# A change to a kernel

A Trainium2 kernel in Tile. Each change is traced through the code before it is run; then its result is given, and at the end why.

## The inputs

From the reference program:

~~~python
kernel_name = 'mk_sandwich_d1_jaxref_r4_25b501'
~~~

The reference program's inputs, by name, type and shape:

~~~text
L0_attn_hidden_states: float32 [16, 512, 256]
L0_attn_Wq: float32 [256, 256]
L0_attn_bq: float32 [256]
L0_attn_Wk: float32 [256, 256]
L0_attn_bk: float32 [256]
L0_attn_Wv: float32 [256, 256]
L0_attn_bv: float32 [256]
L0_ffn_ln_gamma: float32 [256]
L0_ffn_ln_beta: float32 [256]
L0_ffn_abel_w: float32 [256, 256]
L0_ffn_abel_b: float32 [256]
L0_ffn_moe_gate_w: float32 [256, 8]
L0_ffn_moe_gate_b: float32 [8]
L0_ffn_ew1: float32 [8, 256, 512]
L0_ffn_eb1: float32 [8, 512]
L0_ffn_ew2: float32 [8, 512, 256]
L0_ffn_eb2: float32 [8, 256]
L0_ffn_gens: float32 [3, 256, 256]
L0_ffn_gc_w: float32 [512, 1]
L0_ffn_gc_b: float32 [1]
~~~

## The kernel

This version passes the check below. Parts that the changes do not touch are left out, as marked.

~~~python
from contextlib import ExitStack
import concourse.bass as bass
import concourse.tile as tile
from concourse import bass_isa, mybir
from concourse._compat import with_exitstack
# ... lines 6 to 11 stand in the diff
PSUM = bass.MemoryType.PSUM
P = 128
B, S, D = 16, 512, 256
# ... lines 15 to 20 stand in the diff
HALVINGS = 2
MOST_HALVINGS = 100
BIG = 2.0**96
FAR = 2.0**80
ORDER = [1, 2, 0, 7, 3, 4, 5, 6]
MEET = [[(0, 320)], [(0, 512)], [(64, 448)], [(128, 256), (320, 512)]]
MET = [sum(hi - lo for lo, hi in runs) for runs in MEET]
RUNS = [(0, 0, 1, 2), (1, 0, 0, 1), (1, 64, 7, 1), (2, 0, 3, 2), (3, 0, 5, 2)]
@with_exitstack
# ... lines 30 to 53 stand in the diff
        ga = rp.tile([P, NROT, 2, D], F32, name="ga")
        nc.sync.dma_start(ga, a["gens"].rearrange("g (k p) c -> p g k c", p=P))
        gt = rp.tile([P, NROT, 2, D], F32, name="gt")
# ... lines 57 to 64 stand in the diff
            nc.vector.tensor_copy(eye[:, k, k * P : (k + 1) * P], ident)
        rows = rp.tile([P, NROT, 2], F32, name="rows")
        nc.vector.tensor_reduce(rows, ga, AX.X, ALU.add, apply_absolute_value=True)
        rowmax = rp.tile([P, NROT], F32, name="rowmax")
        nc.vector.tensor_reduce(rowmax, rows, AX.X, ALU.max)
        norm = rp.tile([P, NROT], F32, name="norm")
        nc.gpsimd.partition_all_reduce(norm, rowmax, P, bass_isa.ReduceOp.max)
        expo = rp.tile([P, NROT], I32, name="expo")
        nc.vector.tensor_scalar(
            expo, norm.bitcast(I32), 23, None, ALU.logical_shift_right
        )
        more = rp.tile([P, NROT], I32, name="more")
        nc.vector.tensor_scalar(more, expo, -126.0 - HALVINGS, 0.0, ALU.add, ALU.max)
        nc.vector.tensor_scalar(more, more, float(MOST_HALVINGS), None, ALU.min)
        nc.vector.tensor_scalar(expo, more, -1.0, 127.0 - HALVINGS, ALU.mult, ALU.add)
        scale = rp.tile([P, NROT], I32, name="scale")
        nc.vector.tensor_scalar(scale, expo, 23, None, ALU.logical_shift_left)
        scale = scale.bitcast(F32)
        xx = rp.tile([P, NROT, 2, D], F32, name="xx")
        xt = rp.tile([P, NROT, 2, D], F32, name="xt")
        def product(ps, lhs_t, rhs):
            for m in range(2):
                for k in range(2):
                    nc.tensor.matmul(
                        ps[:, m, :],
                        lhs_t[:, k, m * P : (m + 1) * P],
                        rhs[:, k, :],
                        start=k == 0,
                        stop=k == 1,
                    )
        for g in range(NROT):
            nc.vector.tensor_scalar(ga[:, g], ga[:, g], scale[:, g : g + 1], None, ALU.mult)
            nc.vector.tensor_scalar(gt[:, g], gt[:, g], scale[:, g : g + 1], None, ALU.mult)
            nc.vector.scalar_tensor_tensor(
                xx[:, g], ga[:, g], 1.0 / TAYLOR, eye, ALU.mult, ALU.add
            )
        for n in range(TAYLOR - 1, 0, -1):
            for g in range(NROT):
                ps = rps.tile([P, 2, D], F32, tag="a", name="horner")
                product(ps, gt[:, g], xx[:, g])
                nc.vector.scalar_tensor_tensor(
                    xx[:, g], ps, 1.0 / n, eye, ALU.mult, ALU.add
                )
        for g in range(NROT):
            ps = rps.tile([P, 2, D], F32, tag="b", name="flip")
            for k in range(2):
                for m in range(2):
                    nc.tensor.transpose(
                        ps[:, m, k * P : (k + 1) * P], xx[:, g, k, m * P : (m + 1) * P], ident
                    )
            nc.vector.tensor_copy(xt[:, g], ps)
        def square(g):
            ps = rps.tile([P, 2, D], F32, tag="a", name="sq")
            product(ps, xt[:, g], xx[:, g])
            ps_t = rps.tile([P, 2, D], F32, tag="b", name="sq_t")
            product(ps_t, xx[:, g], xt[:, g])
            nc.vector.tensor_copy(xx[:, g], ps)
            nc.scalar.copy(xt[:, g], ps_t)
        for _ in range(HALVINGS):
            for g in range(NROT):
                square(g)
        for g in range(NROT):
            times = nc.values_load(more[0:1, g : g + 1], min_val=0, max_val=MOST_HALVINGS)
            with tc.For_i(0, times, 1):
                square(g)
        ps = rps.tile([P, 2, D], F32, tag="a", name="r12")
        product(ps, xt[:, 1], xx[:, 2])
        nc.vector.tensor_copy(xx[:, 1], ps)
        ps = rps.tile([P, 2, D], F32, tag="a", name="r012")
        product(ps, xt[:, 0], xx[:, 1])
        nc.vector.tensor_copy(rot, ps)
# ... lines 136 to 142 stand in the diff
            st = pool.tile([P, 6], F32, tag="st", name="st")
            nc.vector.bn_stats(st, src(c))
            nc.vector.bn_aggr(mv[:, c, :], st)
        rs = pool.tile([P, 4], F32, tag="rs", name="rs")
        nc.vector.tensor_scalar(rs[:, :n], mv[:, :n, 1], EPS, None, ALU.add)
        nc.gpsimd.tensor_tensor(rs[:, :n], rs[:, :n], neghalf[:, :n], ALU.pow)
        return mv, rs
    def normed(dst, src, mv, rs, c):
        nc.vector.tensor_scalar(
            dst, src, mv[:, c, 0:1], rs[:, c : c + 1], ALU.subtract, ALU.mult
        )
    def flipped(pool, src, k):
        ps = pool.tile([P, 4, P], F32, tag="m", name="flip")
        for c in range(4):
            nc.tensor.transpose(ps[:, c, :], src[:, c, k * P : (k + 1) * P], ident)
        return ps.rearrange("p c t -> p (c t)")
    def met(c):
        at = 0
        for lo, hi in MEET[c]:
            yield slice(lo, hi), slice(at, at + hi - lo)
            at += hi - lo
    def attention(lowered):
        att = ctx.enter_context(ExitStack())
# ... lines 166 to 175 stand in the diff
            nc.scalar.dma_start(t, a[name].rearrange("(k p) c -> p k c", p=P))
            return t
        def const(name, shape, src):
            t = one.tile(shape, F32, name=name)
            nc.scalar.dma_start(t, src)
            return t
        wq, wk, wv = weight("wq", NG * P), weight("wk", NG * P), weight("wv", D)
        bq, bk = const("bq", [P, NG], a["bq"]), const("bk", [P, NG], a["bk"])
        bv = const("bv", [P, D], a["bv"].partition_broadcast(P))
        row_q, row_k = const("row_q", [P, S], a["row_q"]), const("row_k", [P, S], a["row_k"])
        vals = []
        for i in range(2):
            v = one.tile([P, 4, H, 32], F32, name=f"vals{i}")
            nc.gpsimd.memset(v, 0.0)
            nc.gpsimd.memset(v[:, :, :, HD : HD + 1], 1.0)
            vals.append(v)
        tops = []
        for i in range(3 if lowered else 0):
            t = one.tile([P, 4, P], F32, name=f"tops{i}")
            nc.gpsimd.memset(t, 0.0)
# ... lines 196 to 207 stand in the diff
            for i, (kept, w, bias, row) in enumerate(((qs, wq, bq, row_q), (ks, wk, bk, row_k))):
                for g in range(NG):
                    ps = ps_m.tile([P, S], F32, tag="m", name="proj")
                    for k in range(2):
                        nc.tensor.matmul(
                            ps,
                            w[:, k, g * P : (g + 1) * P],
                            ht[:, k, :],
                            start=k == 0,
                            stop=k == 1,
                        )
                    t = qk.tile([P, S], F32, tag="qk"[i], name="qk")
                    own = bias[:, g : g + 1]
                    if i == 1 and not lowered:
                        first = small.tile([P, 1], F32, name="first")
                        nc.vector.tensor_tensor(first, ps[:, 0:1], own, ALU.add)
                        nc.vector.tensor_tensor(first, own, first, ALU.subtract)
                        own = first
                    nc.vector.scalar_tensor_tensor(t, ps, own, row, ALU.add, ALU.add)
                    kept[b, g] = t
            for c in range(4):
                ps = ps_m.tile([P, D], F32, tag="m", name="projv")
                for k in range(2):
                    nc.tensor.matmul(
                        ps,
                        ht[:, k, c * P : (c + 1) * P],
                        wv[:, k, :],
                        start=k == 0,
                        stop=k == 1,
                    )
                nc.vector.tensor_tensor(
                    vals[b % 2][:, c, :, 0:HD],
                    ps.rearrange("p (h d) -> p h d", d=HD),
                    bv.rearrange("p (h d) -> p h d", d=HD),
                    ALU.add,
                )
        def largest(b, g):
            q, k = qs[b, g], ks[b, g]
            top = tops[(b * NG + g) % 3]
            for c in range(4):
                for two_heads in range(2):
                    ps = ps_s.tile([P, 2, S], F32, tag="s", name="score")
# ... lines 250 to 260 left out
                    nc.vector.tensor_reduce(
                        top[:, c, at : at + 33 : 32], ps[:, :, : MET[c]], AX.X, ALU.max
                    )
            nc.vector.tensor_tensor(q, q, flipped(ps_m, top, 0), ALU.add)
        def attend(b, g):
            q, k, v = qs[b, g], ks[b, g], vals[b % 2]
            po = ps_o.tile([P, S], F32, tag="o", name="att")
            order = (1, 2, 0, 3)
            def scores(c):
                got = []
                for two_heads in range(2):
                    ps = ps_s.tile([P, 2, S], F32, tag="s", name="score")
# ... lines 273 to 282 left out
                    pr = pp.tile([P, 2, S], F32, tag="p", name="prob")
                    nc.scalar.activation(
                        pr[:, :, : MET[c]], ps[:, :, : MET[c]], AF.Exp, scale=HD**-0.5
                    )
                    got.append(pr)
# ... lines 288 to 293 left out
                            v[:, c, 4 * g + t, :],
                            got[t // 2][:, t % 2, at],
                            start=c == order[0],
                            stop=c == order[-1] and at.stop == MET[c],
                        )
            before = None
            for c in order:
                got = scores(c)
                if before is not None:
                    weigh(*before)
                before = (c, got)
            weigh(*before)
            if g == 0:
                outs[b] = two.tile([P, NG, S], F32, tag="outs", name="outs")
            nc.scalar.copy(outs[b][:, g, :], po)
            del qs[b, g], ks[b, g]
        def close(b):
            o = outs.pop(b)
            ctxs = two.tile([P, 4, D], F32, name="ctxs")
            for c in range(4):
                ps = ps_m.tile([P, H, 32], F32, tag="m", name="back")
                for g in range(NG):
                    nc.tensor.transpose(
                        ps[:, 4 * g : 4 * g + 4, :].rearrange("p t d -> p (t d)"),
                        o[:, g, c * P : (c + 1) * P],
                        ident,
                    )
                rec = (
                    small.tile([P, H], F32, name="rec") if lowered else sums[:, 4 * b + c, :]
                )
                nc.vector.reciprocal(rec, ps[:, :, HD])
                nc.vector.tensor_tensor(
                    ctxs[:, c, :].rearrange("p (h d) -> p h d", d=HD),
                    ps[:, :, 0:HD],
                    rec.unsqueeze(2).to_broadcast([P, H, HD]),
                    ALU.mult,
                )
# ... lines 331 to 350 stand in the diff
            nc.vector.tensor_scalar(fine, flat, 1 / FAR, None, ALU.is_ge)
            nc.vector.scalar_tensor_tensor(fine, flat, FAR, fine, ALU.is_le, ALU.mult)
            least = one.tile([P, 1], F32, name="least")
            nc.vector.tensor_reduce(least, fine, AX.X, ALU.min)
            nc.vector.tensor_scalar(least, least, 0.5, None, ALU.is_lt)
            most = one.tile([P, 1], F32, name="most")
            nc.gpsimd.partition_all_reduce(most, least, P, bass_isa.ReduceOp.max)
            nc.vector.tensor_copy(left, most)
        att.close()
# ... lines 360 to 398 stand in the diff
                        nc.tensor.matmul(
                            ps[:, j, :],
                            w2t[:, k, m * P : (m + 1) * P],
                            rot[:, k, :],
# ... lines 403 to 565 stand in the diff
    t = f["L0_attn_hidden_states"].dtype
    def heads_apart(w):
        w = w.reshape(*w.shape[:-1], NG, 4, HD)
        wide = np.zeros((*w.shape[:-1], 32), t)
        wide[..., :HD] = w
        return wide.reshape(*w.shape[:-3], NG * P)
    block = np.repeat(ORDER, BLK)
    row_q, row_k = np.zeros((4, 32, S), t), np.zeros((4, 32, S), t)
    row_k[:, HD] = -1.0
    for n in range(8):
        meets = {0, 7, n} | ({n - 1, n + 1} & set(range(8)))
        met = np.isin(block, list(range(8) if n in (0, 7) else meets))
        row_q[:, HD + 1 + n] = block == n
        row_k[:, HD + 1 + n] = np.where(met, 0.0, -BIG)
    lower = np.broadcast_to(np.tril(np.ones((E, E), t), -1).reshape(-1), (P, 4, E * E))
    def cols(v):
        return v.reshape(-1, P).T
    got = {
        "x": f["L0_attn_hidden_states"],
        "wq": heads_apart(f["L0_attn_Wq"].T),
        "wk": heads_apart(f["L0_attn_Wk"].T),
        "wv": f["L0_attn_Wv"].T,
        "bq": cols(heads_apart(f["L0_attn_bq"])),
        "bk": cols(heads_apart(f["L0_attn_bk"])),
        "bv": f["L0_attn_bv"],
        "row_q": row_q.reshape(P, S),
        "row_k": row_k.reshape(P, S),
        "gamma": cols(f["L0_ffn_ln_gamma"]),
# ... lines 594 to 601 stand in the diff
        "gens_t": f["L0_ffn_gens"].transpose(0, 2, 1),
        "gcw": f["L0_ffn_gc_w"].reshape(-1),
        "gcb": f["L0_ffn_gc_b"],
        "lower": lower,
    }
    return {n: np.ascontiguousarray(v) for n, v in got.items()}
def kernel(**inputs):
    import concourse.bacc as bacc
    from concourse.bass_utils import run_bass_kernel_spmd
    nc = bacc.Bacc("TRN2", target_bir_lowering=False, num_devices=1)
    arrays, args = {}, {}
    for name, v in _laid_out(inputs).items():
        arrays[f"in_{name}"] = v
        args[name] = nc.dram_tensor(
            f"in_{name}", v.shape, mybir.dt.from_np(v.dtype), kind="ExternalInput"
        ).ap()
    out = nc.dram_tensor("out_x", (B, S, D), F32, kind="ExternalOutput").ap()
    with tile.TileContext(nc) as tc:
        kernel_body(tc, args, out)
    return run_bass_kernel_spmd(nc, [arrays], core_ids=[0]).results[0]["out_x"]
~~~

## The check

Each version is built for the chip and then run in the instruction-level simulator with its race detector on. The run must end, and the outputs must be finite and agree with the reference within bounds. A version can fail by a data race, a semaphore race, a deadlock, NaN or inf, wrong values, a read of memory that it has not written, or a refusal by the build. The simulator fills memory that was never written with NaN and refuses most reads of bytes that still belong to an earlier tile. Tile gives a tile its slot at its first write; tiles of one tag take their slots in the order in which the code first writes them, while other ready work may be reordered; a deadlock over slots is found when the kernel is built.

## Change 1, to the kernel above

~~~diff
--- before.py
+++ after.py
@@ -6,6 +6,7 @@
 from concourse.masks import make_identity
 F32 = mybir.dt.float32
 I32 = mybir.dt.int32
+BF16 = mybir.dt.bfloat16
 AF = mybir.ActivationFunctionType
 ALU = mybir.AluOpType
 AX = mybir.AxisListType
@@ -15,6 +16,10 @@
 H, HD, BLK = 16, 16, 64
 NG = H // 4
 E, HID = 8, 512
+G = 256
+PAGES = 2 * B * S // G + E - 1
+ROW = D + 3
+NOWHERE = 1 << 20
 NROT = 3
 EPS = 1e-5
 TAYLOR = 12
@@ -30,24 +35,25 @@
 def kernel_body(ctx: ExitStack, tc: tile.TileContext, a: dict, out: bass.AP):
     nc = tc.nc
     x = a["x"]
+    ENG = mybir.EngineType
     keep = ctx.enter_context(tc.tile_pool(name="keep", bufs=1))
     ident = keep.tile([P, P], F32, name="ident")
     make_identity(nc, ident)
     neghalf = keep.tile([P, 4], F32, name="neghalf")
     nc.gpsimd.memset(neghalf, -0.5)
-    def loaded(name, shape, src, engine=None):
-        t = keep.tile(shape, F32, name=name)
-        (engine or nc.scalar).dma_start(t, src)
-        return t
-    def place(b, store=False):
+    rot = keep.tile([P, 2, D], F32, name="rot")
+    left = keep.tile([P, 1], I32, name="left")
+    dram = ctx.enter_context(tc.tile_pool(name="dram", bufs=1, space=bass.MemoryType.DRAM))
+    slots_d = dram.tile([PAGES * G, ROW], F32, name="slots_d")
+    made_d = dram.tile([2 * B * S, D], F32, name="made_d")
+    x1_d = dram.tile([B, P, 4, D], F32, name="x1_d")
+    lin_d = dram.tile([B, P, 4, D], F32, name="lin_d")
+    eb2r_d = dram.tile([E, D], F32, name="eb2r_d")
+    def place(b, t, store=False):
         for c, p0, blk, n in RUNS:
-            here = xall[p0 : p0 + n * BLK, 4 * b + c, :]
+            here = t[p0 : p0 + n * BLK, c, :]
             there = (out if store else x)[b, blk * BLK : (blk + n) * BLK, :]
             nc.sync.dma_start(*((there, here) if store else (here, there)))
-    xall = keep.tile([P, 4 * B, D], F32, name="xall")
-    rot = keep.tile([P, 2, D], F32, name="rot")
-    eb2r = keep.tile([E, D], F32, name="eb2r")
-    left = keep.tile([P, 1], I32, name="left")
     with tc.tile_pool(name="rots", bufs=1) as rp, tc.tile_pool(
         name="rotps", bufs=2, space=PSUM
     ) as rps:
@@ -57,8 +63,6 @@
         nc.scalar.dma_start(gt, a["gens_t"].rearrange("g (k p) c -> p g k c", p=P))
         eb2t = rp.tile([P, 2, E], F32, name="eb2t")
         nc.scalar.dma_start(eb2t, a["eb2_t"].rearrange("(k p) e -> p k e", p=P))
-        for b in range(B):
-            place(b)
         eye = rp.tile([P, 2, D], F32, name="eye")
         nc.vector.memset(eye, 0.0)
         for k in range(2):
@@ -136,7 +140,9 @@
         ps = rps.tile([E, D], F32, tag="b", name="eb2ps")
         for k in range(2):
             nc.tensor.matmul(ps, eb2t[:, k, :], rot[:, k, :], start=k == 0, stop=k == 1)
+        eb2r = rp.tile([E, D], F32, name="eb2r")
         nc.vector.tensor_copy(eb2r, ps)
+        nc.sync.dma_start(eb2r_d, eb2r)
     def norms(pool, src, n):
         mv = pool.tile([P, 4, 2], F32, tag="mv", name="mv")
         for c in range(n):
@@ -166,10 +172,12 @@
         one = att.enter_context(tc.tile_pool(name="one", bufs=1))
         two = att.enter_context(tc.tile_pool(name="two", bufs=2))
         small = att.enter_context(tc.tile_pool(name="small", bufs=6))
+        xp = att.enter_context(tc.tile_pool(name="xp", bufs=4))
         qk = att.enter_context(tc.tile_pool(name="qk", bufs=6))
+        rt = att.enter_context(tc.tile_pool(name="route", bufs=2))
         pp = att.enter_context(tc.tile_pool(name="probs", bufs=6))
         ps_s = att.enter_context(tc.tile_pool(name="ps_s", bufs=2, space=PSUM))
-        ps_o = att.enter_context(tc.tile_pool(name="ps_o", bufs=1, space=PSUM))
+        ps_o = att.enter_context(tc.tile_pool(name="ps_o", bufs=2, space=PSUM))
         ps_m = att.enter_context(tc.tile_pool(name="ps_m", bufs=2, space=PSUM))
         def weight(name, cols):
             t = one.tile([P, 2, cols], F32, name=name)
@@ -196,12 +204,15 @@
             tops.append(t)
         if not lowered:
             sums = one.tile([P, B * 4, H], F32, name="sums")
-        qs, ks, outs = {}, {}, {}
+        qs, ks, outs, xs = {}, {}, {}, {}
+        def load(b):
+            xs[b] = xp.tile([P, 4, D], F32, name="x")
+            place(b, xs[b])
         def project(b):
-            mv, rs = norms(small, lambda c: xall[:, 4 * b + c, :], 4)
-            h = two.tile([P, 4, D], F32, name="h")
-            for c in range(4):
-                normed(h[:, c, :], xall[:, 4 * b + c, :], mv, rs, c)
+            mv, rs = norms(small, lambda c: xs[b][:, c, :], 4)
+            h = one.tile([P, 4, D], F32, name="h")
+            for c in range(4):
+                normed(h[:, c, :], xs[b][:, c, :], mv, rs, c)
             ht = two.tile([P, 2, S], F32, name="ht")
             for k in range(2):
                 nc.scalar.copy(ht[:, k, :], flipped(ps_m, h, k))
@@ -331,20 +342,219 @@
             mv, rs = norms(small, lambda c: ctxs[:, c, :], 4)
             for c in range(4):
                 normed(ctxs[:, c, :], ctxs[:, c, :], mv, rs, c)
-            here = xall[:, 4 * b : 4 * b + 4, :]
-            nc.gpsimd.tensor_tensor(here, here, ctxs, ALU.add)
+            nc.gpsimd.tensor_tensor(xs[b], xs[b], ctxs, ALU.add)
+            nc.sync.dma_start(x1_d[b], xs[b])
+        gamma, beta = const("gamma", [P, 2], a["gamma"]), const("beta", [P, 2], a["beta"])
+        wa = const("wa", [P, 2, D + E], a["wa"].rearrange("(k p) c -> p k c", p=P))
+        ba = const("ba", [P, D + E], a["ba"].partition_broadcast(P))
+        lower = const("lower", [P, 4, E * E], a["lower"])
+        under = lower[:, 0, :].rearrange("p (e f) -> p e f", e=E)
+        before = one.tile([P, 2, P], BF16, name="before")
+        nc.gpsimd.memset(before, 1.0)
+        nc.gpsimd.affine_select(
+            before[:, 0, :], before[:, 0, :], [[1, P]], ALU.is_gt, 0.0, channel_multiplier=-1
+        )
+        number = one.tile([P, 2, 4, E], F32, name="number")
+        nc.gpsimd.iota(
+            number,
+            [[0, 8], [1, E]],
+            channel_multiplier=0,
+            allow_small_or_imprecise_dtypes=True,
+        )
+        empty = one.tile([P, ROW], F32, name="empty")
+        nc.gpsimd.memset(empty, 0.0)
+        nc.gpsimd.memset(empty.bitcast(I32)[:, D : D + 1], NOWHERE)
+        nc.scalar.dma_start(
+            slots_d.rearrange("(n p) c -> p n c", p=P),
+            empty.unsqueeze(1).to_broadcast([P, PAGES * G // P, ROW]),
+        )
+        count = one.tile([P, 5, E], F32, name="count")
+        nc.vector.memset(count[:, 4, :], 0.0)
+        filled = one.tile([P, E], F32, name="filled")
+        nc.vector.memset(filled, 0.0)
+        behind = one.tile([P, E], F32, name="behind")
+        nc.vector.memset(behind, 0.0)
+        def route(b, lg, rows):
+            big = [P, 4, E, E]
+            over = rt.tile(big, F32, name="over")
+            ties = rt.tile(big, F32, name="ties")
+            others = lg.unsqueeze(2).to_broadcast(big)
+            own = lg.unsqueeze(3).to_broadcast(big)
+            nc.vector.tensor_tensor(over, others, own, ALU.is_gt)
+            nc.vector.tensor_tensor(ties, others, own, ALU.is_equal)
+            flat = "p c e f -> p (c e f)"
+            nc.gpsimd.tensor_tensor(
+                ties.rearrange(flat),
+                ties.rearrange(flat),
+                lower.rearrange("p c e -> p (c e)"),
+                ALU.mult,
+            )
+            nc.gpsimd.tensor_tensor(
+                over.rearrange(flat), over.rearrange(flat), ties.rearrange(flat), ALU.add
+            )
+            rank = rt.tile([P, 4, E], F32, name="rank")
+            nc.vector.tensor_reduce(rank, over, AX.X, ALU.add)
+            chosen = rt.tile([P, 2, 4, E], F32, name="chosen")
+            for r in range(2):
+                nc.vector.tensor_scalar(chosen[:, r], rank, float(r), None, ALU.is_equal)
+            either = rt.tile([P, 4, E], BF16, name="either")
+            nc.vector.tensor_scalar(either, rank, 2.0, None, ALU.is_lt)
+            first = rt.tile([P, 4], F32, name="top")
+            nc.vector.tensor_reduce(first, lg, AX.X, ALU.max)
+            work = rt.tile([P, 2, 4, E], F32, name="work")
+            nc.vector.tensor_tensor(work[:, 0], chosen[:, 1], lg, ALU.mult)
+            apart = rt.tile([P, 4], F32, name="apart")
+            nc.vector.tensor_reduce(apart, work[:, 0], AX.X, ALU.add)
+            nc.vector.tensor_tensor(apart, first, apart, ALU.subtract)
+            nc.scalar.activation(first, apart, AF.Tanh, scale=0.5)
+            nc.vector.tensor_scalar(rows[:, 0, :, D + 1], first, 0.5, 0.5, ALU.mult, ALU.add)
+            nc.vector.tensor_scalar(rows[:, 1, :, D + 1], first, -0.5, 0.5, ALU.mult, ALU.add)
+            ps = ps_m.tile([P, 2, 4, E], F32, tag="m", name="places")
+            for i in range(2):
+                nc.tensor.matmul(
+                    ps[:, i].rearrange("p c e -> p (c e)"),
+                    before[:, i, :],
+                    either.rearrange("p c e -> p (c e)"),
+                    start=True,
+                    stop=True,
+                )
+            nc.vector.tensor_copy(count[:, 0, :], count[:, 4, :])
+            for c in range(4):
+                nc.vector.tensor_tensor(
+                    count[:, c + 1, :], count[:, c, :], ps[:, 1, c, :], ALU.add
+                )
+            place_ = rt.tile([P, 4, E], F32, name="place_")
+            nc.vector.tensor_tensor(place_, ps[:, 0], count[:, 0:4, :], ALU.add)
+            whole = rt.tile([P, E], I32, name="whole")
+            nc.vector.tensor_scalar(whole, count[:, 4, :], float(G - 1), None, ALU.add)
+            nc.vector.tensor_scalar(
+                whole, whole, G.bit_length() - 1, None, ALU.logical_shift_right
+            )
+            now = rt.tile([P, E], F32, name="now")
+            nc.vector.tensor_copy(now, whole)
+            used = rt.tile([P, 1], F32, name="used")
+            nc.vector.tensor_reduce(used, filled, AX.X, ALU.add)
+            more = rt.tile([P, E], F32, name="more")
+            nc.vector.tensor_tensor(more, now, filled, ALU.subtract)
+            earlier = rt.tile([P, E, E], F32, name="earlier")
+            nc.vector.tensor_tensor(
+                earlier, under, more.unsqueeze(1).to_broadcast([P, E, E]), ALU.mult
+            )
+            ahead = rt.tile([P, E], F32, name="ahead")
+            nc.vector.tensor_reduce(ahead, earlier, AX.X, ALU.add)
+            nc.vector.scalar_tensor_tensor(
+                ahead, ahead, used, filled, ALU.add, ALU.subtract
+            )
+            step = rt.tile([P, E], F32, name="step")
+            nc.vector.scalar_tensor_tensor(
+                step, ahead, float(G), behind, ALU.mult, ALU.subtract
+            )
+            edge = rt.tile([P, E], F32, name="edge")
+            nc.vector.tensor_scalar(edge, filled, float(G), None, ALU.mult)
+            wide = [P, 4, E]
+            further = rt.tile(wide, F32, name="further")
+            nc.vector.tensor_tensor(
+                further, place_, edge.unsqueeze(1).to_broadcast(wide), ALU.is_ge
+            )
+            nc.vector.tensor_tensor(
+                further, further, step.unsqueeze(1).to_broadcast(wide), ALU.mult
+            )
+            nc.vector.tensor_tensor(
+                place_, place_, behind.unsqueeze(1).to_broadcast(wide), ALU.add
+            )
+            nc.vector.tensor_tensor(place_, place_, further, ALU.add)
+            nc.vector.tensor_scalar(more, more, 0.0, None, ALU.is_gt)
+            nc.vector.tensor_tensor(more, more, step, ALU.mult)
+            nc.vector.tensor_tensor(behind, behind, more, ALU.add)
+            nc.vector.tensor_copy(filled, now)
+            both = [P, 2, 4, E]
+            nc.vector.tensor_tensor(
+                work, chosen, place_.unsqueeze(1).to_broadcast(both), ALU.mult
+            )
+            slot = rt.tile([P, 2, 4], F32, name="slot")
+            nc.vector.tensor_reduce(slot, work, AX.X, ALU.add)
+            slot_i = rt.tile([P, 2, 4], I32, name="slot_i")
+            nc.vector.tensor_copy(slot_i, slot)
+            nc.gpsimd.tensor_tensor(
+                chosen.rearrange("p r c e -> p (r c e)"),
+                chosen.rearrange("p r c e -> p (r c e)"),
+                number.rearrange("p r c e -> p (r c e)"),
+                ALU.mult,
+            )
+            nc.vector.tensor_reduce(slot, chosen, AX.X, ALU.add)
+            nc.vector.tensor_copy(rows.bitcast(I32)[:, :, :, D + 2], slot)
+            nc.gpsimd.iota(
+                rows.bitcast(I32)[:, :, :, D],
+                [[B * S, 2], [P, 4]],
+                base=b * S,
+                channel_multiplier=1,
+            )
+            return slot_i
+        def enter(b):
+            x1 = xs.pop(b)
+            mv, rs = norms(small, lambda c: x1[:, c, :], 4)
+            xi = one.tile([P, 4, D], F32, name="xi")
+            for c in range(4):
+                normed(xi[:, c, :], x1[:, c, :], mv, rs, c)
+            mv, rs = norms(small, lambda c: xi[:, c, :], 4)
+            rows = two.tile([P, 2, 4, ROW], F32, name="rows")
+            z = rows[:, 0, :, 0:D]
+            for c in range(4):
+                normed(z[:, c, :], xi[:, c, :], mv, rs, c)
+            nc.gpsimd.tensor_copy(rows[:, 1, :, 0:D], z)
+            xn = one.tile([P, 2, S], F32, name="xn")
+            for k in range(2):
+                nc.vector.tensor_scalar(
+                    xn[:, k, :],
+                    flipped(ps_m, z, k),
+                    gamma[:, k : k + 1],
+                    beta[:, k : k + 1],
+                    ALU.mult,
+                    ALU.add,
+                )
+            lin = two.tile([P, 4, D + E], F32, name="lin")
+            for c in range(4):
+                ps = ps_m.tile([P, D + E], F32, tag="m", name="abel")
+                for k in range(2):
+                    nc.tensor.matmul(
+                        ps,
+                        xn[:, k, c * P : (c + 1) * P],
+                        wa[:, k, :],
+                        start=k == 0,
+                        stop=k == 1,
+                    )
+                nc.vector.tensor_tensor(lin[:, c, :], ps, ba, ALU.add)
+            nc.sync.dma_start(lin_d[b], lin[:, :, 0:D])
+            slot_i = route(b, lin[:, :, D : D + E], rows)
+            for c in range(4):
+                for r in range(2):
+                    nc.gpsimd.indirect_dma_start(
+                        slots_d,
+                        bass.IndirectOffsetOnAxis(slot_i[:, r, c : c + 1], 0),
+                        rows[:, r, c, :],
+                        None,
+                        bounds_check=PAGES * G - 1,
+                        oob_is_err=False,
+                    )
+        for b in range(2):
+            load(b)
         project(0)
         if lowered:
             largest(0, 0)
         for n in range(B * NG):
             b, g = divmod(n, NG)
+            if g == 0 and b + 2 < B:
+                load(b + 2)
             if g == 2 and b + 1 < B:
                 project(b + 1)
             if lowered and n + 1 < B * NG:
                 largest(*divmod(n + 1, NG))
             attend(b, g)
+            if g == 1 and b:
+                enter(b - 1)
             if g == NG - 1:
                 close(b)
+        enter(B - 1)
         if not lowered:
             flat = sums.rearrange("p c h -> p (c h)")
             fine = one.tile([P, B * 4 * H], F32, name="fine")
@@ -360,39 +570,34 @@
     attention(lowered=False)
     again = nc.values_load(left[0:1, 0:1], min_val=0, max_val=1)
     with tc.If(again > 0):
-        for b in range(B):
-            place(b)
         attention(lowered=True)
     with ExitStack() as ffn:
         one = ffn.enter_context(tc.tile_pool(name="wone", bufs=1))
         two = ffn.enter_context(tc.tile_pool(name="wtwo", bufs=2))
-        four = ffn.enter_context(tc.tile_pool(name="w4k", bufs=2))
-        small = ffn.enter_context(tc.tile_pool(name="wsmall", bufs=2))
-        ps_m = ffn.enter_context(tc.tile_pool(name="pw_m", bufs=2, space=PSUM))
-        ps_h = ffn.enter_context(tc.tile_pool(name="pw_h", bufs=3, space=PSUM))
-        ps_e = ffn.enter_context(tc.tile_pool(name="pw_e", bufs=3, space=PSUM))
-        def const(name, shape, src):
-            t = one.tile(shape, F32, name="w_" + name)
+        ps_t = ffn.enter_context(tc.tile_pool(name="pw_t", bufs=2, space=PSUM))
+        ps_h = ffn.enter_context(tc.tile_pool(name="pw_h", bufs=4, space=PSUM))
+        ps_e = ffn.enter_context(tc.tile_pool(name="pw_e", bufs=2, space=PSUM))
+        def const(name, shape, src, dtype=F32):
+            t = one.tile(shape, dtype, name="w_" + name)
             nc.scalar.dma_start(t, src)
             return t
         gamma, beta = const("gamma", [P, 2], a["gamma"]), const("beta", [P, 2], a["beta"])
-        wa = const("wa", [P, 2, D + E], a["wa"].rearrange("(k p) c -> p k c", p=P))
-        ba = const("ba", [P, D + E], a["ba"].partition_broadcast(P))
-        eb1 = const("eb1", [P, E, HID // P], a["eb1"])
         gcw = const("gcw", [P, 2 * D], a["gcw"].partition_broadcast(P))
         gcb = const("gcb", [P, 1], a["gcb"].partition_broadcast(P))
-        lower = const("lower", [P, 4, E * E], a["lower"])
         nc.vector.tensor_scalar(gcb, gcb, 0.5, None, ALU.mult)
-        w1, w2 = [], []
+        whose = const(
+            "whose",
+            [1, PAGES],
+            slots_d.bitcast(I32).rearrange("(n g) c -> n g c", g=G)[:, 0, D + 2].unsqueeze(0),
+            I32,
+        )
+        eb2r = const("eb2r", [P, E, D], eb2r_d.partition_broadcast(P))
+        w2 = one.tile([P, E, HID // P, D], F32, name="w2")
         for e in range(E):
-            w = one.tile([P, 2, HID], F32, name=f"w1_{e}")
-            nc.sync.dma_start(w, a["ew1"][e].rearrange("(k p) c -> p k c", p=P))
-            w1.append(w)
-            w2t = four.tile([P, 2, HID], F32, tag="4k", name="w2t")
+            w2t = two.tile([P, 2, HID], F32, name="w2t")
             nc.scalar.dma_start(w2t, a["ew2_t"][e].rearrange("(k p) c -> p k c", p=P))
-            w = one.tile([P, HID // P, D], F32, name=f"w2_{e}")
             for half in range(2):
-                ps = ps_m.tile([P, 2, D], F32, tag="m", name="w2r")
+                ps = ps_h.tile([P, 2, D], F32, tag="h", name="w2r")
                 for j in range(2):
                     m = 2 * half + j
                     for k in range(2):
@@ -403,163 +608,150 @@
                             start=k == 0,
                             stop=k == 1,
                         )
-                nc.vector.tensor_copy(w[:, 2 * half : 2 * half + 2, :], ps)
-            w2.append(w)
-        def route(lg):
-            big = [P, 4, E, E]
-            over = small.tile(big, F32, name="over")
-            ties = small.tile(big, F32, name="ties")
-            others = lg.unsqueeze(2).to_broadcast(big)
-            own = lg.unsqueeze(3).to_broadcast(big)
-            nc.vector.tensor_tensor(over, others, own, ALU.is_gt)
-            nc.vector.tensor_tensor(ties, others, own, ALU.is_equal)
-            flat = "p c e f -> p (c e f)"
-            nc.gpsimd.tensor_tensor(
-                ties.rearrange(flat),
-                ties.rearrange(flat),
-                lower.rearrange("p c e -> p (c e)"),
-                ALU.mult,
-            )
-            nc.gpsimd.tensor_tensor(
-                over.rearrange(flat), over.rearrange(flat), ties.rearrange(flat), ALU.add
-            )
-            rank = small.tile([P, 4, E], F32, name="rank")
-            nc.vector.tensor_reduce(rank, over, AX.X, ALU.add)
-            first = small.tile([P, 4], F32, name="first")
-            nc.vector.tensor_reduce(first, lg, AX.X, ALU.max)
-            w = small.tile([P, 4, E], F32, name="w")
-            nc.vector.scalar_tensor_tensor(w, rank, 1.0, lg, ALU.is_equal, ALU.mult)
-            apart = small.tile([P, 4], F32, name="apart")
-            nc.vector.tensor_reduce(apart, w, AX.X, ALU.add)
-            nc.vector.tensor_tensor(apart, first, apart, ALU.subtract)
-            share = small.tile([P, 4, 2], F32, name="share")
-            nc.scalar.activation(first, apart, AF.Tanh, scale=0.5)
-            nc.vector.tensor_scalar(share[:, :, 0], first, 0.5, 0.5, ALU.mult, ALU.add)
-            nc.vector.tensor_scalar(share[:, :, 1], first, -0.5, 0.5, ALU.mult, ALU.add)
-            w_2 = small.tile([P, 4, E], F32, name="w_2")
-            nc.vector.scalar_tensor_tensor(
-                w, rank, 0.0, share[:, :, 0:1].to_broadcast([P, 4, E]), ALU.is_equal, ALU.mult
-            )
-            nc.vector.scalar_tensor_tensor(
-                w_2, rank, 1.0, share[:, :, 1:2].to_broadcast([P, 4, E]), ALU.is_equal, ALU.mult
-            )
-            nc.vector.tensor_tensor(w, w, w_2, ALU.add)
-            return w
-        def enter(b):
-            mv, rs = norms(small, lambda c: xall[:, 4 * b + c, :], 4)
-            xi = two.tile([P, 4, D], F32, name="xi")
-            for c in range(4):
-                normed(xi[:, c, :], xall[:, 4 * b + c, :], mv, rs, c)
-            mv, rs = norms(small, lambda c: xi[:, c, :], 4)
-            z = four.tile([P, 4, D], F32, tag="4k", name="z")
-            for c in range(4):
-                normed(z[:, c, :], xi[:, c, :], mv, rs, c)
-            xn = two.tile([P, 2, S], F32, name="xn")
+                nc.vector.tensor_copy(w2[:, e, 2 * half : 2 * half + 2, :], ps)
+        def fetch(n):
+            e = nc.values_load(
+                whose[0:1, n : n + 1],
+                engines=[ENG.SP, ENG.PE, ENG.DVE],
+                min_val=0,
+                max_val=E - 1,
+                skip_runtime_bounds_check_because="each is below E, or 0",
+            )
+            w1 = two.tile([P, 2 * HID + HID // P], F32, name="w1")
+            nc.sync.dma_start(w1, a["w1"][bass.ds(e, 1)].rearrange("e p c -> p (e c)"))
+            rows = two.tile([P, 2, ROW], F32, name="rows", bufs=4)
+            nc.sync.dma_start(
+                rows, slots_d[n * G : (n + 1) * G, :].rearrange("(j p) c -> p j c", p=P)
+            )
+            ps = ps_t.tile([P, 2, 2, P], F32, name="flip")
+            xn = two.tile([P, 2, G], F32, name="xn")
             for k in range(2):
+                for j in range(2):
+                    nc.tensor.transpose(
+                        ps[:, k, j, :], rows[:, j, k * P : (k + 1) * P], ident
+                    )
                 nc.vector.tensor_scalar(
                     xn[:, k, :],
-                    flipped(ps_m, z, k),
+                    ps[:, k].rearrange("p j t -> p (j t)"),
                     gamma[:, k : k + 1],
                     beta[:, k : k + 1],
                     ALU.mult,
                     ALU.add,
                 )
-            lin = one.tile([P, 4, D + E], F32, name="lin")
-            for c in range(4):
-                ps = ps_m.tile([P, D + E], F32, tag="m", name="abel")
+            return e, w1, rows, xn
+        def hidden(w1, xn):
+            h = two.tile([P, HID // P, G], F32, name="hid")
+            for m in range(HID // P):
+                ps = ps_h.tile([P, G], F32, tag="h", name="hid_ps")
                 for k in range(2):
                     nc.tensor.matmul(
                         ps,
-                        xn[:, k, c * P : (c + 1) * P],
-                        wa[:, k, :],
+                        w1[:, k * HID + m * P : k * HID + (m + 1) * P],
+                        xn[:, k, :],
                         start=k == 0,
                         stop=k == 1,
                     )
-                nc.vector.tensor_tensor(lin[:, c, :], ps, ba, ALU.add)
-            both = two.tile([P, 4, 2 * D], F32, name="both")
-            nc.scalar.activation(both[:, :, 0:D], lin[:, :, 0:D], AF.Gelu)
-            w = route(lin[:, :, D : D + E])
-            wt_ps = ps_m.tile([E, 4, P], F32, tag="m", name="wt_ps")
-            for c in range(4):
-                nc.tensor.transpose(wt_ps[:, c, :], w[:, c, :], ident)
-            wt = one.tile([E, 4, P], F32, name="wt")
-            nc.scalar.copy(wt, wt_ps)
-            for half in range(2):
-                ps = ps_m.tile([P, 2, D], F32, tag="m", name="bias")
-                for j in range(2):
+                nc.scalar.activation(
+                    h[:, m, :], ps, AF.Gelu, bias=w1[:, 2 * HID + m : 2 * HID + m + 1]
+                )
+            return h
+        def result(e, rows, h):
+            made = two.tile([P, 2, D], F32, name="made")
+            ps = ps_e.tile([P, 2, D], F32, name="eo")
+            for j in range(2):
+                for m in range(HID // P):
                     nc.tensor.matmul(
-                        ps[:, j, :], wt[:, 2 * half + j, :], eb2r, start=True, stop=True
-                    )
-                nc.scalar.copy(both[:, 2 * half : 2 * half + 2, D : 2 * D], ps)
-            return xi, xn, both, w
-        def experts(xn, both, w):
-            def hidden(e):
-                h = two.tile([P, HID // P, S], F32, name="hid")
-                for m in range(HID // P):
-                    ps = ps_h.tile([P, S], F32, tag="h", name="hid_ps")
-                    for k in range(2):
-                        nc.tensor.matmul(
-                            ps,
-                            w1[e][:, k, m * P : (m + 1) * P],
-                            xn[:, k, :],
-                            start=k == 0,
-                            stop=k == 1,
-                        )
-                    nc.scalar.activation(h[:, m, :], ps, AF.Gelu, bias=eb1[:, e, m : m + 1])
-                return h
-            def result(e, h):
-                for half in range(2):
-                    ps = ps_e.tile([P, 2, D], F32, tag="e", name="eo")
-                    for j in range(2):
-                        c = 2 * half + j
-                        for m in range(HID // P):
-                            nc.tensor.matmul(
-                                ps[:, j, :],
-                                h[:, m, c * P : (c + 1) * P],
-                                w2[e][:, m, :],
-                                start=m == 0,
-                                stop=m == HID // P - 1,
-                            )
-                    for j in range(2):
-                        c = 2 * half + j
-                        acc = both[:, c, D : 2 * D]
-                        nc.vector.scalar_tensor_tensor(
-                            acc, ps[:, j, :], w[:, c, e : e + 1], acc, ALU.mult, ALU.add
-                        )
-            h = hidden(0)
-            for e in range(E):
-                later = hidden(e + 1) if e + 1 < E else None
-                result(e, h)
-                h = later
-        def leave(b, xi, both):
-            gate = small.tile([P, 4], F32, name="gate")
-            for c in range(4):
-                junk = one.tile([P, 2 * D], F32, name="junk")
-                nc.vector.tensor_tensor_reduce(
-                    junk, both[:, c, :], gcw, 1.0, 0.0, ALU.mult, ALU.add, gate[:, c : c + 1]
-                )
-            nc.scalar.activation(gate, gate, AF.Tanh, bias=gcb, scale=0.5)
-            nc.vector.tensor_scalar(gate, gate, 0.5, 0.5, ALU.mult, ALU.add)
-            abel, moe = both[:, :, 0:D], both[:, :, D : 2 * D]
-            nc.gpsimd.tensor_tensor(moe, moe, abel, ALU.subtract)
+                        ps[:, j, :],
+                        h[:, m, j * P : (j + 1) * P],
+                        w2[:, bass.ds(e, 1), m, :].rearrange("p e d -> p (e d)"),
+                        start=m == 0,
+                        stop=m == HID // P - 1,
+                    )
+            for j in range(2):
+                nc.vector.tensor_tensor(
+                    made[:, j, :],
+                    ps[:, j, :],
+                    eb2r[:, bass.ds(e, 1), :].rearrange("p e d -> p (e d)"),
+                    ALU.add,
+                )
+                nc.vector.tensor_scalar(
+                    made[:, j, :], made[:, j, :], rows[:, j, D + 1 : D + 2], None, ALU.mult
+                )
+                nc.gpsimd.indirect_dma_start(
+                    made_d,
+                    bass.IndirectOffsetOnAxis(rows.bitcast(I32)[:, j, D : D + 1], 0),
+                    made[:, j, :],
+                    None,
+                    bounds_check=2 * B * S - 1,
+                    oob_is_err=False,
+                )
+        fetched = fetch(0)
+        h = hidden(*fetched[1::2])
+        for n in range(PAGES):
+            e, _, rows, _ = fetched
+            if n + 1 < PAGES:
+                fetched = fetch(n + 1)
+                later = hidden(*fetched[1::2])
+            result(e, rows, h)
+            h = later
+    with ExitStack() as end:
+        one = end.enter_context(tc.tile_pool(name="eone", bufs=1))
+        four = end.enter_context(tc.tile_pool(name="efour", bufs=4))
+        small = end.enter_context(tc.tile_pool(name="esmall", bufs=4))
+        gcw = one.tile([P, 2 * D], F32, name="e_gcw")
+        nc.scalar.dma_start(gcw, a["gcw"].partition_broadcast(P))
+        gcb = one.tile([P, 1], F32, name="e_gcb")
+        nc.scalar.dma_start(gcb, a["gcb"].partition_broadcast(P))
+        nc.vector.tensor_scalar(gcb, gcb, 0.5, None, ALU.mult)
+        def leave(b):
+            x1 = four.tile([P, 4, D], F32, name="x1")
+            nc.sync.dma_start(x1, x1_d[b])
+            abel = four.tile([P, 4, D], F32, name="abel")
+            nc.sync.dma_start(abel, lin_d[b])
+            moe = four.tile([P, 2, 4, D], F32, name="moe")
+            for r in range(2):
+                nc.scalar.dma_start(
+                    moe[:, r],
+                    made_d.rearrange("(r b c p) d -> r b p c d", r=2, b=B, p=P)[r, b],
+                )
+            nc.scalar.activation(abel, abel, AF.Gelu)
+            mv, rs = norms(small, lambda c: x1[:, c, :], 4)
+            xi = four.tile([P, 4, D], F32, name="xi")
+            for c in range(4):
+                normed(xi[:, c, :], x1[:, c, :], mv, rs, c)
             nc.gpsimd.tensor_tensor(xi, xi, abel, ALU.add)
+            y = moe[:, 0]
+            nc.vector.tensor_tensor(y, y, moe[:, 1], ALU.add)
+            gate = small.tile([P, 4, 2], F32, name="gate")
+            for c in range(4):
+                for i, t in enumerate((abel, y)):
+                    junk = four.tile([P, D], F32, name="junk")
+                    nc.vector.tensor_tensor_reduce(
+                        junk,
+                        t[:, c, :],
+                        gcw[:, i * D : (i + 1) * D],
+                        1.0,
+                        0.0,
+                        ALU.mult,
+                        ALU.add,
+                        gate[:, c, i : i + 1],
+                    )
+            g = small.tile([P, 4], F32, name="g")
+            nc.vector.tensor_tensor(g, gate[:, :, 0], gate[:, :, 1], ALU.add)
+            nc.scalar.activation(g, g, AF.Tanh, bias=gcb, scale=0.5)
+            nc.vector.tensor_scalar(g, g, 0.5, 0.5, ALU.mult, ALU.add)
+            nc.gpsimd.tensor_tensor(y, y, abel, ALU.subtract)
             for c in range(4):
                 nc.vector.scalar_tensor_tensor(
-                    xi[:, c, :], moe[:, c, :], gate[:, c : c + 1], xi[:, c, :], ALU.mult, ALU.add
+                    xi[:, c, :], y[:, c, :], g[:, c : c + 1], xi[:, c, :], ALU.mult, ALU.add
                 )
             mv, rs = norms(small, lambda c: xi[:, c, :], 4)
             for c in range(4):
                 normed(xi[:, c, :], xi[:, c, :], mv, rs, c)
-            here = xall[:, 4 * b : 4 * b + 4, :]
-            nc.gpsimd.tensor_tensor(here, here, xi, ALU.add)
-            place(b, store=True)
-        entered = enter(0)
+            nc.gpsimd.tensor_tensor(x1, x1, xi, ALU.add)
+            place(b, x1, store=True)
         for b in range(B):
-            xi, xn, both, w = entered
-            if b + 1 < B:
-                entered = enter(b + 1)
-            experts(xn, both, w)
-            leave(b, xi, both)
+            leave(b)
 def _laid_out(i):
     import numpy as np
     f = {n: np.asarray(v) for n, v in i.items()}
@@ -594,8 +786,13 @@
         "beta": cols(f["L0_ffn_ln_beta"]),
         "wa": np.concatenate([f["L0_ffn_abel_w"], f["L0_ffn_moe_gate_w"]], 1),
         "ba": np.concatenate([f["L0_ffn_abel_b"], f["L0_ffn_moe_gate_b"]]),
-        "ew1": f["L0_ffn_ew1"],
-        "eb1": f["L0_ffn_eb1"].reshape(E, HID // P, P).transpose(2, 0, 1),
+        "w1": np.concatenate(
+            [
+                f["L0_ffn_ew1"].reshape(E, 2, P, HID).transpose(0, 2, 1, 3).reshape(E, P, 2 * HID),
+                f["L0_ffn_eb1"].reshape(E, HID // P, P).transpose(0, 2, 1),
+            ],
+            2,
+        ),
         "ew2_t": f["L0_ffn_ew2"].transpose(0, 2, 1),
         "eb2_t": f["L0_ffn_eb2"].T,
         "gens": f["L0_ffn_gens"],
~~~

### Trace

1. Hunks in order.
- Constants: `G = 256`, `PAGES = 2*16*512//256 + 7 = 71`, `ROW = 259`, `NOWHERE = 1 << 20`.
- `keep` loses `xall` and `eb2r`; a DRAM pool gains `slots_d` [18176, 259], `made_d`, `x1_d`, `lin_d`, `eb2r_d`; `place` takes a tile.
- Rotation phase: the `x` loads go; `eb2r` is stored to `eb2r_d`.
- Attention pools: new `xp` (4), `route` (2); PSUM `ps_o` goes from 1 to 2 bufs.
- `load(b)`; `h` moves to `one`.
- `close` stores `x1_d`; `route` and `enter` move into `attention`, with a fill of `slots_d` and indirect scatters into it.
- The `If` branch loses its reloads.
- FFN: PSUM pools 2, 4, 2; `whose`, `eb2r`, one `w2`; `fetch`, `hidden`, `result` with register `e`.
- New `end` phase; host array `w1`.

2. PSUM banks. Attention: tag "s" is [P,2,512] fp32, 4 KiB, 2 banks x 2 = 4. `ps_o` 1 x 2 = 2. Tag "m": the largest tile is 2 KiB ("abel" 1056 B, "places" 256 B), 2 banks. Total 8 of 8. FFN: 2 + 4 + 2 = 8, each tile at most 2 KiB. Both fit exactly.

3. SBUF in attention, bytes per partition, sizes rounded to 32.
- `keep`: 512 + 32 + 2048 + 32 = 2624.
- `one`: wq 4096, wk 4096, wv 2048, bq/bk 64, bv 1024, rows 4096, vals 16384, sums 4096, h 4096, gamma/beta 64, wa 2112, ba 1056, lower 1024, before 512, number 256, empty 1056, counters 224, xi 4096, xn 4096, fine 4096, 64 = 58656.
- `two`: (ht 4096 + outs 8192 + ctxs 4096 + rows 8288 + lin 4224) x 2 = 57792.
- `xp` 16384; `qk` 2 tags x 6 x 2048 = 24576; `probs` 24576; `route` about 3.7 KiB x 2; `small` about 1.3 KiB.
The total is about 193,500 B, 189 KiB, against the roughly 208 KiB the Trainium skill, "SBUF — State Buffer", gives as usable. The lowered pass trades sums and fine for 6 KiB of tops. FFN holds w2 32 KiB, eb2r 8 KiB and small tiles; `end` holds 4 x 21 KiB. There is room.

4. Slots. Can `load(b + 2)` wait on a tile freed later? At b=2, g=0 the live tiles are x1 (popped by `enter(1)` at g=1), x2, x3, and the new x4 takes the slot of x0, last read by `enter(0)` during b=1. Four bufs suffice. In `fetch`, w1(n+1) takes the slot of w1(n-1), read by `hidden` earlier; hid(n+1) follows `result(n-1)`. No cycle forms.

5. Counts. `before[:, 0]` keeps 1 where column - partition > 0, so the matmul gives each token the number of earlier partitions choosing that expert; `before[:, 1]` is all ones and gives totals. Both matmuls are single `start=True, stop=True` writes to disjoint columns of one bank; the second clears only bits, and the first's data stays. bf16 0/1 operands are exact. `count[:, 4, :]` is memset before `tensor_copy(count[:, 0, :], count[:, 4, :])`.

6. Pages, one expert e. Batch 0, count 300, lower experts open 3 pages: now = (300+255)>>8 = 2, ahead = 3, step = 768, edge = 0; slots 768..1067, pages 3 and 4; behind = 768. Batch 1, count reaches 600, used = 9, nothing earlier: now = 3, ahead = 9 - 2 = 7, step = 1792 - 768 = 1024, edge = 512. Place 300 gives 1068, continuing page 4; place 512 gives 512+768+1024 = 2304 = page 9. A batch with `more` = 0 leaves `behind` alone. At the end the sum of ceil(count/256) over 8 experts with total 16384 is at most 64 + 7 = 71 = `PAGES`. Slots are unique and in bounds.

7. Row contents. `rows` in `enter` has 0:D written by `normed` and the GpSimd copy, D by the iota (r*8192 + b*512 + c*128 + p), D+1 by the shares, D+2 by the copy of `slot`. All 259 columns are written before the scatter. `made_d` is read as "(r b c p)", the same order. `number` follows [[0,8],[1,E]], so `chosen * number` sums to the expert index. Slot 0 of every used page is filled; unused pages keep 0 at D+2.

8. Empty slots. `empty` is zero with `NOWHERE` at D; xn = beta there, results are finite, scaled by share 0, and index 1048576 exceeds `bounds_check=16383` with `oob_is_err=False`. Every one of the 16384 rows of `made_d` is written once. The bit pattern 1<<20 read as fp32 is a finite subnormal, and the transposes read only columns 0:256.

9. DRAM order. The fill of `slots_d`, the 128 scatters, `whose` and `rows` all name the same pool tile, so Tile chains them; likewise `x1_d`, `lin_d`, `made_d`, `eb2r_d`. The lowered pass refills `slots_d`, resets the counters, reloads `x` through `load`, and overwrites all stores. If the first pass held NaN logits, all ranks would be 0; on a chip the bounds check and the refill would likely cover that. The fill is 9088 rows over 16 engines at most 568... corrected: 18176 rows, 1136 descriptors per engine, below 65,535.

10. The `whose` load. The source is `slots_d.bitcast(I32).rearrange("(n g) c -> n g c", g=G)[:, 0, D + 2].unsqueeze(0)`, shape [1, 71], last dim stepping 256 x 259 = 66304 elements. The destination is a contiguous [1, 71] tile. The Trainium skill, "DMA: Bandwidth & Descriptors", states that a strided last dim lowers to one descriptor per element and advises a contiguous last dim. `const` calls `nc.scalar.dma_start(t, src)` with no further argument. The printed DMAs of the passing version all have contiguous last dims; this one is the first with single-element runs. 71 four-byte descriptors break no hardware limit. Whether the builder refuses such a pattern the Trainium skill does not say; the place stays open as a risk, not a finding.

11. Register operands. `e` is loaded for SP, PE and DVE, which are the engines of the `w1` DMA, the matmul's moving operand and the `eb2r` add; ACT reads its bias from the fetched `w1` at static columns 1024+m. The dynamic offsets into `w2` and `eb2r` lie in the free dim, e x 1024 and e x 256 elements, inside the tiles for e ≤ 7. The 71 loads depend only on `whose`; if scheduled early, many registers are live together. The Trainium skill does not say how many exist. Open risk.

12. FFN arithmetic. `w1` layout k*HID + column, then four bias columns, matches the slices. In `eo`, group j=0 finishes its four matmuls before j=1 starts, and matmuls complete in program order. made = (h·W2·rot + eb2r[e]) x share equals the old weighted sum. `leave` recomputes xi from `x1_d`, applies Gelu to `lin_d`, splits the gate dot product over the halves of `gcw`, then forms xi + abel + g(moe - abel), as before.

13. Engine legality. GpSimd operands (`ties`, `chosen`, `rows`, `xs`, `y`) are all SBUF; each DVE instruction has at most one PSUM input.

14. Weighing. No fault certain on every schedule was traced. The open places, steps 10 and 11, would both appear as refusals at build and rest on builder behaviour not printed. The riskiest access is the scatter into `slots_d`, closed by the unique slots of step 6 and `bounds_check=PAGES * G - 1`. The forecast is a pass with modest confidence, a build refusal next.

Verdict before the run: it passes the check (chance of passing: 52 in 100).

### Result

The version passed the check. It also gave the right result on a Trainium2 chip.

## Why change 1 passed

A near version read memory that it had not written, or went out of bounds:

~~~text
RuntimeError: Attempt to read data for sbuf tensor rows_1329 (id: 159) accessed memory that's partially uninitialized
~~~

From that version to this one:

~~~diff
--- before.py
+++ after.py
@@ -19,5 +19,5 @@
 G = 256
 PAGES = 2 * B * S // G + E - 1
-ROW = D + 4
+ROW = D + 3
 NOWHERE = 1 << 20
 NROT = 3
~~~

The weakest place is the scatter in `enter`, which reads `rows[:, r, c, :]`, the whole row of `ROW` columns. The rule comes from the check and the near version's message: every byte such a scatter reads from its tile must have been written first.

`rows` has no memset. Its writers cover `0:D` (`normed` into `z`, and `nc.gpsimd.tensor_copy(rows[:, 1, :, 0:D], z)`), `D` (the iota), `D + 1` (the two shares) and `D + 2` (the copy of `slot`). That is 256 + 3 = 259 columns, and `ROW = D + 3` makes the tile exactly that wide.

With `ROW = D + 4` the row has 260 columns and nothing writes `D + 3`. The scatter then reads 259 written columns and one unwritten, which fits "partially uninitialized". The message names `rows_1329` but no instruction. Three printed tiles carry that name, and only the `rows` of `enter` has an unwritten part: the `rows` of the rotation phase is written whole by `tensor_reduce` and does not depend on `ROW`, and the `rows` of `fetch` is filled whole by a DMA from `slots_d`, which `empty` fills whole.

No printed line uses column `D + 3`, so on a chip the near version would likely carry one stale word along without effect (not run). The version with `D + 3` gave the right result on the chip.

The trace in hindsight. The forecast was right. Step 7 decided it, counting a writer for each of the 259 columns, though step 14 named slot uniqueness as the closing line. Step 3 has two wrong sizes: `route` "about 3.7 KiB" is 3616 B per buf, and `small` "about 1.3 KiB" is 768 B (960 B lowered); the total is 192,608 B, still fitting. Step 9's "9088 rows" was corrected there to 18176. Step 10 is wrong to call the `whose` load the first DMA with single-element runs: the passing version's `gcb` load into a `[P, 1]` tile already moves one element per partition. The result settles steps 10 and 11: the build took the strided `whose` load and the 71 register loads. Step 5 rested on unprinted `affine_select` behaviour, step 9 on Tile's tracking of DRAM tiles; its NaN-logit case is a guess that no run shows.

To carry over. When a change packs data and tag columns into one tile that has no memset and a DMA sends whole rows of it, list the writer of every column and compare the count with the width constant.
